# A change to a kernel

A Trainium2 kernel in raw Bass. Each change is traced through the code before it is run; then its result is given, and at the end why.

## The inputs

The reference program's inputs, by name, type and shape:

~~~text
x: float32 [128, 64, 128]
ctx_1024: float32 [128, 64, 128]
L0_attn_Wqkv: float32 [128, 3072]
L0_attn_Wo: float32 [1024, 128]
L0_attn_bo: float32 [128]
L0_xattn_Wq: float32 [128, 128]
L0_xattn_Wk: float32 [128, 128]
L0_xattn_Wv: float32 [128, 128]
L0_xattn_Wo: float32 [128, 128]
L0_ffn_gate_w: float32 [16, 128]
L0_ffn_gate_b: float32 [16]
L0_ffn_We1: float32 [16, 128, 64]
L0_ffn_be1: float32 [16, 64]
L0_ffn_We2: float32 [16, 64, 128]
L0_ffn_be2: float32 [16, 128]
L0_ffn_We3: float32 [16, 128, 64]
L0_ffn_be3: float32 [16, 64]
L0_ffn_ws1: float32 [128, 128]
L0_ffn_bs1: float32 [128]
L0_ffn_ws2: float32 [128, 128]
L0_ffn_bs2: float32 [128]
L0_ffn_ws3: float32 [128, 128]
L0_ffn_bs3: float32 [128]
~~~

## The kernel

This version passes the check below. Parts that the changes do not touch are left out, as marked.

~~~python
import numpy as np
import concourse.bass as bass
from concourse import mybir
from contextlib import ExitStack
def decoder_block(nc, x, ctx_in, Wqkv, Wo_a, bo, Wq, Wk, Wv, Wo_x, gate_w, gate_b,
                  We1, be1, We2, be2, We3, be3, ws1, bs1, ws2, bs2, ws3, bs3, out):
    fp32, bf16 = mybir.dt.float32, mybir.dt.bfloat16
    ALU, ACT, AX = mybir.AluOpType, mybir.ActivationFunctionType, mybir.AxisListType.X
    B, S, D = x.shape
    P = 128
    GB = 16
    GROUPS = B // GB
    TOK = GB * S
    T = TOK // P
    QT = 4
    Q = T // QT
    H, POOL, DH = 16, 8, 64
    HI = H * POOL
    XH, XC = 16, 8
    HALF = XH // 2
    E, EG, EI = 16, 4, 64
    EP = E // 2
    CH = 512
    CHUNKS = TOK // CH
    EPS = 1e-5
    AGENT_SCALE = DH ** -0.5 / (S // POOL)
    X_SCALE = XC ** -0.5
    MASKED = -1e9
    FAR, FARTHER = 1e30, 1e32
# ... lines 30 to 38 left out
    UNITS = CHUNKS * (EP + 1)
    PAIRED = [k for k in range(UNITS) if k % (EP + 1)]
    pair = [k % (EP + 1) - 1 if k % (EP + 1) else EP for k in range(UNITS)]
    RINGS = {"att": (att, 4),
# ... lines 43 to 55 left out
    with ExitStack() as ctx:
        def sb(name, shape, dt=fp32):
            return ctx.enter_context(nc.sbuf_tensor(name, shape, dt))
        def sem(name):
            return ctx.enter_context(nc.semaphore(name))
        KQ = sb("KQ", [P, 8, TOK])
        Kx, Qx = KQ[:, 0:4, :], KQ[:, 4:8, :]
        wqkv = KQ[:, 0:3, :].rearrange("p a n -> p (a n)")
        wT = KQ[:, 3:6, :].rearrange("p a (b n) -> p (a b) n", n=P)
        woa = KQ[:, 6:7, :].rearrange("p a (b n) -> p (a b) n", n=D)
        xw = KQ[:, 7, 0:512].rearrange("p (a n) -> p a n", n=D)
        gw = KQ[0:E, 7, 512:512 + D]
# ... lines 68 to 103 left out
        M = sb("M", [P, 2, GB, HI])
# ... lines 105 to 108 left out
        e2 = sb("e2", [P, Q, QT, HI])
        m2 = sb("m2", [P, QT * H])
        l2 = sb("l2", [P, QT * H])
        r2 = sb("r2", [P, QT * H])
        p1T = sb("p1T", [P, QT, 2, HI])
        p2T = sb("p2T", [P, TOK])
        PXUT = sb("PXUT", [P, 2, GB, HI])
        PX, UT = PXUT[:, 0], PXUT[:, 1]
        U = PX
        ctxT = sb("ctxT", [P, TOK])
        Vb = sb("Vb", [P, T, XH // 2, 2, 2 * XC])
        mx = sb("mx", [P, 4, HALF])
        lx = sb("lx", [P, 4, HALF])
        rx = sb("rx", [P, 4, HALF])
        PR = 2 * QT
        pr = PXUT[:].rearrange("p a b h -> p (a b h)").rearrange("p (k h s) -> p k h s", k=PR, s=S)
        pT = M[:, 0].rearrange("p b h -> p (b h)").rearrange("p (k j q) -> p k j q", k=4, q=P)
        On = sb("On", [P, 2, 2, P])
        TE = T * E
# ... lines 128 to 140 left out
        combsT = sb("combsT", [P, TOK], bf16)
        sil = sb("sil", [P, 2, CH])
        hid = sb("hid", [P, 2, CH])
        hT = sb("hT", [P, 2, CH])
        two = [ctx.enter_context(nc.psum_tensor(f"banks{k}", [P, 1024], fp32)) for k in range(4)]
        banks = [two[k // 2][:, 512 * (k % 2):512 * (k % 2) + 512] for k in range(8)]
        bank = {"att": banks[0:4], "h1": banks[4:5], "h3": banks[5:6], "c": banks[6:7], "y": banks[7:8],
                "pt": banks[4:6], "ol": banks[6:7], "yx": banks[7:8]}
        full = {(r, k): sem(f"{r}{k}_full") for r, (_, n) in RINGS.items() for k in range(n)}
        loaded_w, loaded_m, spread_wo = sem("loaded_w"), sem("loaded_m"), sem("spread_wo")
        const_step, consts, plane_ready = sem("const_step"), sem("consts"), sem("plane_ready")
        setup_ps, setup_cp = sem("setup_ps"), sem("setup_cp")
        x_loaded, c_loaded, xr_ready = sem("x_loaded"), sem("c_loaded"), sem("xr_ready")
        var_ready, rstd_ready, xn_ready, xnT_ready = (
            sem("var_ready"), sem("rstd_ready"), sem("xn_ready"), sem("xnT_ready"))
        var3_ready, rstd3_ready, xn3_ready, xnT3_ready = (
            sem("var3_ready"), sem("rstd3_ready"), sem("xn3_ready"), sem("xnT3_ready"))
        ctxT_ready, Kx_ready, V_ready = sem("ctxT_ready"), sem("Kx_ready"), sem("V_ready")
        pooled_ready, M_ready = sem("pooled_ready"), sem("M_ready")
        d1_ready, d2_ready, e1_ready, e2_ready = sem("d1_ready"), sem("d2_ready"), sem("e1_ready"), sem("e2_ready")
        p2_ready, p1T_ready, p2T_ready = sem("p2_ready"), sem("p1T_ready"), sem("p2T_ready")
        PX_ready, UT_ready, U_ready, attn_added = sem("PX_ready"), sem("UT_ready"), sem("U_ready"), sem("attn_added")
        Qx_ready, mx_ready, dx_ready, pr_ready = sem("Qx_ready"), sem("mx_ready"), sem("dx_ready"), sem("pr_ready")
        rx_ready, pn_ready, pT_ready = sem("rx_ready"), sem("pn_ready"), sem("pT_ready")
        On_ready, xattn_added = sem("On_ready"), sem("xattn_added")
        dg_ready, gex_ready, comb_ready, combT_ready = (
            sem("dg_ready"), sem("gex_ready"), sem("comb_ready"), sem("combT_ready"))
        sil_ready, hid_ready, hT_ready = sem("sil_ready"), sem("hid_ready"), sem("hT_ready")
        out_ready, stored = sem("out_ready"), sem("stored")
        vec_a, vec_e = sem("vec_a"), sem("vec_e")
        LINKS_A, LINKS_E = 44, 31
        read = {"gate": (dg_ready, 1, 0), "combS": (combT_ready, 3, 0), "combT_0": (combT_ready, 3, 1),
# ... lines 173 to 188 left out
        for k in range(UNITS):
            read[f"H1_{k}"] = (sil_ready, UNITS, k)
            if k in PAIRED:
                read |= {f"H3_{k}": (hid_ready, len(PAIRED), PAIRED.index(k)), f"C_{k}": (hT_ready, UNITS, k)}
            else:
                read[f"H3_{k}"] = (hT_ready, UNITS, k)
        block = ctx.enter_context(nc.Block())
        def ps(name):
            return bank[place[name][0]][place[name][1]]
        def wait_free(pe, g, name):
            ring, k, use, _, at = place[name]
            if use:
                signal, per, n = read[RINGS[ring][0][at - RINGS[ring][1]]]
                pe.wait_ge(signal, g * per + n + 1)
            elif ring == "yx":
                pe.wait_ge(out_ready, CHUNKS * g)
            elif ring == "att" and k % 2 == 0:
                pe.wait_ge(pr_ready, 2 * T * g)
        def wait_full(eng, g, name):
            ring, k, use, per, _ = place[name]
            eng.wait_ge(full[ring, k], g * per + use + 1)
        def fulled(name):
            return full[place[name][:2]]
        def run(eng, both):
            both(None, 0)
            with eng.Fori(0, GROUPS - 1) as e:
                both(e, e + 1)
            both(GROUPS - 1, None)
        SETUP = [("T", s) for s in range(3)] + [("W", s) for s in range(6)] + [("X", 0)]
        @block.sync
        def _(sp):
            sp.dma_start(wqkv, Wqkv).then_inc(loaded_w, 16)
            sp.dma_start(woa, Wo_a.rearrange("(b p) d -> p b d", p=P)).then_inc(loaded_w, 16)
            for n, w in enumerate((Wq, Wk, Wv, Wo_x)):
                sp.dma_start(xw[:, n, :], w).then_inc(loaded_w, 16)
            sp.dma_start(gw, gate_w).then_inc(loaded_w, 16)
            sp.dma_start(xin[:], x_v[0]).then_inc(x_loaded, 16)
            sp.dma_start(cin[:], c_v[0]).then_inc(c_loaded, 16)
            sp.dma_start(gb[:], gate_b.partition_broadcast(P)).then_inc(loaded_m, 16)
            sp.dma_start(bo_b[:], bo.partition_broadcast(P)).then_inc(loaded_m, 16)
            for w_sb, we, ws in ((w1, We1, ws1), (w3, We3, ws3)):
                sp.dma_start(w_sb[:, 0:E, :], we.rearrange("e d i -> d e i")).then_inc(loaded_m, 16)
                sp.dma_start(w_sb[:, E:E + 2, :], ws.rearrange("d (e i) -> d e i", i=EI)).then_inc(loaded_m, 16)
            sp.dma_start(w2[:, 0:EP, :], We2.rearrange("(p a) i d -> (a i) p d", a=2)).then_inc(loaded_m, 16)
            sp.dma_start(w2[:, EP, :], ws2).then_inc(loaded_m, 16)
            with nc.allow_non_contiguous_dma("biases, a column each, once"):
                for b_sb, be, bs in ((b1, be1, bs1), (b3, be3, bs3)):
                    sp.dma_start(b_sb[:, 0:EP], be.rearrange("(p a) i -> (a i) p", a=2)).then_inc(loaded_m, 16)
                    sp.dma_start(b_sb[:, EP:EP + 1], bs.rearrange("(p a) -> p a", a=1)).then_inc(loaded_m, 16)
            sp.wait_ge(consts, 1)
            sp.dma_start(b2x[0:E, :], be2).then_inc(loaded_m, 16)
            sp.dma_start(b2x[E:E + 1, :], bs2.rearrange("(a d) -> a d", a=1)).then_inc(loaded_m, 16)
            sp.wait_ge(consts, 3)
            sp.wait_ge(setup_cp, len(SETUP))
            for s in range(2):
                for b in range(2):
                    for gq in range(4):
                        sp.dma_start(woM[32 * gq + 16 * b:32 * gq + 16 * b + 16, s, b, :],
                                     xwT[64 * s + 16 * gq:64 * s + 16 * gq + 16, 3, :]).then_inc(spread_wo, 16)
            with sp.Fori(1, GROUPS) as g:
                sp.wait_ge(xr_ready, g)
                sp.dma_start(xin[:], x_v[bass.ds(g, 1)].rearrange("a p t d -> (a p) t d")).then_inc(x_loaded, 16)
                sp.wait_ge(ctxT_ready, 2 * g)
                sp.dma_start(cin[:], c_v[bass.ds(g, 1)].rearrange("a p t d -> (a p) t d")).then_inc(c_loaded, 16)
        @block.gpsimd
        def _(pool):
            steps = [0]
            def step(ins):
                steps[0] += 1
                ins.then_inc(const_step, 1)
                pool.wait_ge(const_step, steps[0])
            step(nc.gpsimd.memset(b2x[:], 0.0))
            nc.gpsimd.memset(mhalf[:], -0.5).then_inc(consts, 1)
            nc.gpsimd.memset(ident[:], 0.0)
            nc.gpsimd.memset(onehot3[:], 0.0)
            nc.gpsimd.memset(maskb[:], 0.0)
            nc.gpsimd.memset(beats[:], 0.0)
            step(nc.gpsimd.memset(planes[:], X_SCALE))
            step(nc.gpsimd.affine_select(out=ident[:], in_=ident[:], compare_op=ALU.not_equal, fill=1.0, base=0,
                                         pattern=[[-1, P]], channel_multiplier=1))
            nc.gpsimd.tensor_copy(identb[:], ident[:]).then_inc(consts, 1)
            nc.gpsimd.memset(woM[:], 0.0)
            nc.gpsimd.memset(p1T[:], 0.0)
            nc.gpsimd.memset(Vb[:], 0.0)
            nc.gpsimd.memset(xnT[:, TOK:TOK + S], 0.0)
            nc.gpsimd.memset(combs[:], 0.0)
            step(nc.gpsimd.memset(comb[:], 0.0))
            nc.gpsimd.memset(comb[:, :, E:E + 1], 1.0)
            nc.gpsimd.iota(down[:], pattern=[[-1, E]], base=E, channel_multiplier=0,
                           allow_small_or_imprecise_dtypes=True)
            for k in range(3):
                step(nc.gpsimd.affine_select(out=onehot3[:], in_=onehot3[:], compare_op=ALU.not_equal, fill=1.0,
                                             base=-E * k, pattern=[[-1, E]], channel_multiplier=1))
            step(nc.gpsimd.affine_select(out=planes[:], in_=planes[:], compare_op=ALU.is_ge, fill=0.0, base=0,
                                         pattern=[[-XC, 4], [-4 * XC, 4]], channel_multiplier=1))
            step(nc.gpsimd.affine_select(out=planes[:], in_=planes[:], compare_op=ALU.is_ge, fill=0.0, base=XC - 1,
                                         pattern=[[XC, 4], [4 * XC, 4]], channel_multiplier=-1))
            for r in range(2):
                rr = slice(64 * r, 64 * r + 64)
                step(nc.gpsimd.affine_select(out=maskb[rr], in_=maskb[rr], compare_op=ALU.is_ge, fill=MASKED, base=0,
                                             pattern=[[0, HALF], [-1, S]], channel_multiplier=1))
            step(nc.gpsimd.tensor_copy(spread[:].rearrange("r p a i -> r (p a) i"),
                                       onehot3[:].unsqueeze(2).to_broadcast([P, E, EI])))
            nc.gpsimd.memset(mhalf[:], -0.5).then_inc(consts, 1)
            pool.wait_ge(consts, 3)
            pool.wait_ge(setup_cp, len(SETUP))
            nc.gpsimd.memset(Qx, 0.0).then_inc(consts, 1)
            pool.wait_ge(loaded_m, 16 * 14)
            def store(e, c):
                pool.wait_ge(out_ready, CHUNKS * e + c + 1)
                dst = o_v[e] if isinstance(e, int) else o_v[bass.ds(e, 1)].rearrange("a p t d -> (a p) t d")
                pool.dma_start(dst[:, QT * c:QT * c + QT, :], xo[:, QT * c:QT * c + QT, :]).then_inc(stored, 16)
            def both(e, g):
                if g is not None:
                    pool.wait_ge(var_ready, 2 * g + 1)
                    nc.gpsimd.tensor_tensor(rstda[:], va[:], mhalf[:], ALU.pow).then_inc(rstd_ready, 1)
                if e is not None:
                    pool.wait_ge(var3_ready, e + 1)
                    nc.gpsimd.tensor_tensor(rstdb[:], vb[:], mhalf[:], ALU.pow).then_inc(rstd3_ready, 1)
                if g is not None:
                    pool.wait_ge(xn_ready, 2 * g + 1)
                    if e is not None:
                        pool.wait_ge(xattn_added, T * g)
                    nc.gpsimd.tensor_tensor(xr[:], xin[:], bo_b[:].unsqueeze(1).to_broadcast([P, T, D]),
                                            ALU.add).then_inc(xr_ready, 1)
                if e is not None:
                    store(e, 0)
                if g is not None:
                    pool.wait_ge(var_ready, 2 * g + 2)
                    nc.gpsimd.tensor_tensor(rstda[:], va[:], mhalf[:], ALU.pow).then_inc(rstd_ready, 1)
                if e is not None:
                    store(e, 1)
                if g is not None:
                    for k in range(2 * T):
                        pool.wait_ge(rx_ready, 2 * T * g + k + 1)
                        p = pr[:, k % PR]
                        nc.gpsimd.tensor_tensor(p, p, rx[:, k % 4].unsqueeze(2).to_broadcast([P, HALF, S]),
                                                ALU.mult).then_inc(pn_ready, 1)
            run(pool, both)
            pool.wait_ge(stored, 16 * CHUNKS * GROUPS)
        @block.tensor
        def _(pe):
            mm, turn_over = nc.tensor.matmul, nc.tensor.transpose
            pe.wait_ge(consts, 2)
            pe.wait_ge(loaded_w, 16 * 7)
            for n, (kind, s) in enumerate(SETUP):
                dst = two[n % 3]
                if n >= 3:
                    pe.wait_ge(setup_cp, n - 2)
                if kind == "T":
                    for k in range(8):
                        c0 = (8 * s + k) * P
                        last = turn_over(dst[:, P * k:P * k + P], wqkv[:, c0:c0 + P], ident[:])
                elif kind == "W":
                    if s == 0:
                        pe.wait_ge(setup_cp, 3)
                    for k in range(8):
                        h = 8 * (s % 2) + k
                        rr = slice(64 * (h % 2), 64 * (h % 2) + 64)
                        a = (wT[rr, h // 2, :], wT[rr, h // 2, :], wT[rr, 16 + h // 2, :])[s // 2]
                        b = (wT[rr, 8 + h // 2, :], wT[rr, h // 2, :], woa[rr, h // 2, :])[s // 2]
                        c0 = 512 * (h % 2) + P * (k // 2)
                        last = mm(dst[:, c0:c0 + P], a, b, start=True, stop=True)
                else:
                    for k in range(4):
                        turn_over(dst[:, P * k:P * k + P], xw[:, k, :], ident[:])
                    last = turn_over(dst[:, 512:512 + E], gw, ident[0:E, 0:E])
                last.then_inc(setup_ps, 1)
            pe.wait_ge(setup_cp, len(SETUP))
            pe.wait_ge(spread_wo, 16 * 16)
            pe.wait_ge(loaded_m, 16 * 14)
            pe.wait_ge(consts, 4)
            def four(g, name, src, n):
                wait_free(pe, g, name)
                for t in range(4):
                    last = turn_over(ps(name)[:, P * t:P * t + P], src[:, 4 * n + t, :], ident[:])
                last.then_inc(fulled(name), 1)
            def up(e, k):
                for ring, w in (("H1", w1), ("H3", w3)):
                    name = f"{ring}_{k}"
                    wait_free(pe, e, name)
                    mm(ps(name)[:], w[:, 2 * pair[k]:2 * pair[k] + 2, :],
                       xnT3[:, CH * (k // (EP + 1)):CH * (k // (EP + 1)) + CH], start=True,
                       stop=True).then_inc(fulled(name), 1)
            def weight(e, k):
                name = f"C_{k}"
                c = k // (EP + 1)
                wait_free(pe, e, name)
                mm(ps(name)[:], spread[:, pair[k], :, :], combsT[:, CH * c:CH * c + CH], start=True,
                   stop=True).then_inc(fulled(name), 1)
            def down_to(e, k):
                c, n = k // (EP + 1), k % (EP + 1)
                name = f"Y_{c}"
                if n == 0:
                    wait_free(pe, e, name)
                pe.wait_ge(hT_ready, UNITS * e + k + 1)
                for t in range(4):
                    mm(ps(name)[:, P * t:P * t + P], hT[:, k % 2, P * t:P * t + P], w2[:, pair[k], :],
                       start=(n == 0 and t == 0), stop=False, skip_group_check=True)
                if n == EP:
                    pe.wait_ge(combT_ready, 3 * e + 2 + c)
                    for t in range(4):
                        t0 = CH * c + P * t
                        last = mm(ps(name)[:, P * t:P * t + P], combT[:, t0:t0 + P], b2x[:],
                                  start=False, stop=True, skip_group_check=True)
                    last.then_inc(fulled(name), 1)
            def unit(e, k):
                if e is None:
                    return
                up(e, k)
                if k in PAIRED:
                    weight(e, k)
                if k == EP + 1:
                    four(e, "combT_0", comb, 0)
                if k:
                    down_to(e, k - 1)
                if k == EP + 1:
                    four(e, "combT_1", comb, 1)
            def scores_1(g, n):
                name = f"s1_{n}"
                wait_free(pe, g, name)
                if n == 0:
                    pe.wait_ge(M_ready, 8 * g + 4)
                for k in range(4):
                    b = 4 * n + k
                    last = mm(ps(name)[:, P * k:P * k + P], M[:, 0, b, :], xnT[:, S * b:S * b + P],
                              start=True, stop=True)
                last.then_inc(fulled(name), 1)
            def scores_2(g, q):
                name = f"s2_{q}"
                wait_free(pe, g, name)
                if q == 0:
                    pe.wait_ge(M_ready, 8 * g + 8)
                for k in range(8):
                    b, r = 8 * q + k, k % 2
                    last = mm(ps(name)[64 * r:64 * r + 64, P * (k // 2):P * (k // 2) + P],
                              xnT[:, S * b:S * b + S], M[:, 1, b, :], start=True, stop=True)
                last.then_inc(fulled(name), 1)
# ... lines 427 to 440 left out
            def pool_tokens(g, q):
                pe.wait_ge(p1T_ready, 2 * g + q + 1)
                for k in range(2):
                    name = f"PX_{2 * q + k}"
                    wait_free(pe, g, name)
                    for t in range(2):
                        last = mm(ps(name)[:, 256 * t:256 * t + 256], xn[:, 4 * q + 2 * k + t, :],
                                  p1T[:, 2 * k + t, :, :], start=True, stop=True)
                    last.then_inc(fulled(name), 1)
# ... lines 450 to 462 left out
            def turn(g, k):
                name = f"PT_{k}"
                wait_free(pe, g, name)
                pe.wait_ge(pn_ready, 2 * T * g + k + 1)
                src = pr[:, k % PR, :, :].rearrange("p h s -> p (h s)")
                for j in range(4):
                    last = turn_over(ps(name)[:, P * j:P * j + P], src[:, P * j:P * j + P], ident[:])
                last.then_inc(fulled(name), 1)
            def values(g, t):
                name = f"OL_{t}"
                wait_free(pe, g, name)
                for s in range(2):
                    pe.wait_ge(pT_ready, 2 * T * g + 2 * t + s + 1)
                    for gq in range(4):
                        j = 4 * s + gq
                        rr = slice(32 * gq, 32 * gq + 32)
                        p = pT[:, (2 * t + s) % 4, gq, :]
                        last = mm(ps(name)[rr, P * s:P * s + P], Vb[:, t, j, :, :].rearrange("p a c -> p (a c)"),
                                  p, start=True, stop=True, tile_position=(0, 32 * gq))
                last.then_inc(fulled(name), 1)
            def project(g, t):
                name = f"Yx_{t}"
                wait_free(pe, g, name)
                pe.wait_ge(On_ready, T * g + t + 1)
                for s in range(2):
                    for r in range(2):
                        last = mm(ps(name)[64 * r:64 * r + 64, 0:P], On[:, t % 2, s, 64 * r:64 * r + 64],
                                  woM[:, s, r, :], start=(s == 0), stop=(s == 1))
                last.then_inc(fulled(name), 1)
            def values_of(g, n):
                wait_free(pe, g, f"V_{n}")
                for k in range(4):
                    b = 4 * n + k
                    for r in range(2):
                        last = mm(ps(f"V_{n}")[64 * r:64 * r + 64, P * k:P * k + P],
                                  ctxT[:, S * b:S * b + S], xwT[:, 2, :], start=True, stop=True)
                last.then_inc(fulled(f"V_{n}"), 1)
            def keys_of(g, c):
                wait_free(pe, g, f"KT_{c}")
                mm(ps(f"KT_{c}")[:], xwT[:, 1, :], ctxT[:, 512 * c:512 * c + 512], start=True,
                   stop=True).then_inc(fulled(f"KT_{c}"), 1)
            def moments(g, n):
                A = A1 if n < 4 else A2
                wait_free_unless(g, f"M_{n}", "xnT1")
                for k in range(4):
                    last = mm(ps(f"M_{n}")[:, P * k:P * k + P], A[:, 4 * (n % 4) + k, :], pooled[:],
                              start=True, stop=True)
                last.then_inc(fulled(f"M_{n}"), 1)
            def both(e, g):
# ... lines 512 to 570 left out
                if g is not None:
# ... lines 572 to 584 left out
                    for n in range(4):
                        wait_free_unless(g, f"UT_{n}", "PX")
                        for k in range(4):
                            h = 4 * n + k
# ... lines 589 to 593 left out
                    for n in range(4):
                        wait_free_unless(g, f"U_{n}", "UT")
                        for k in range(4):
                            last = turn_over(ps(f"U_{n}")[:, P * k:P * k + P], UT[:, 4 * n + k, :], ident[:])
# ... lines 598 to 601 left out
                    for q in range(Q):
                        wait_free_unless(g, f"Ya_{q}", "U")
                        for k in range(8):
                            b, r = 8 * q + k, k % 2
                            last = mm(ps(f"Ya_{q}")[64 * r:64 * r + 64, P * (k // 2):P * (k // 2) + P],
                                      p2T[:, S * b:S * b + S], U[:, b, :], start=True, stop=True)
                        last.then_inc(fulled(f"Ya_{q}"), 1)
                else:
                    for k in range(4, 11):
                        unit(e, k)
# ... lines 612 to 618 left out
                if g is not None:
                    for c in range(2):
                        wait_free(pe, g, f"QT_{c}")
                        pe.wait_ge(xnT_ready, 4 * g + 3 + c)
                        mm(ps(f"QT_{c}")[:], xwT[:, 0, :], xnT[:, 512 * c:512 * c + 512], start=True,
                           stop=True).then_inc(fulled(f"QT_{c}"), 1)
                unit(e, 17)
                if e is not None:
                    down_to(e, 17)
                if g is not None:
                    pe.wait_ge(Kx_ready, 2 * g + 2)
                    pe.wait_ge(V_ready, 4 * g + 4)
                    pe.wait_ge(Qx_ready, 2 * g + 2)
                    for k in range(4):
                        scores(g, k)
                    for t in range(T):
                        for k in (2 * t, 2 * t + 1):
                            if t:
                                turn(g, k - 2)
# ... lines 638 to 643 left out
                    project(g, T - 2)
            def wait_free_unless(g, name, waited):
                before = att[place[name][4] - 4]
                if not before.startswith(waited + "_"):
                    wait_free(pe, g, name)
            run(pe, both)
        @block.scalar
        def _(act):
            cp = nc.scalar.copy
            for n, (kind, s) in enumerate(SETUP):
                act.wait_ge(setup_ps, n + 1)
                src = two[n % 3][:].rearrange("p (k d) -> p k d", d=P)
                if kind == "T":
                    cp(wT[:, 8 * s:8 * s + 8, :], src).then_inc(setup_cp, 1)
                elif kind == "W":
                    dst = (A1, A2, Wvo)[s // 2]
                    cp(dst[:, 8 * (s % 2):8 * (s % 2) + 8, :].rearrange("p (k r) d -> p r k d", r=2),
                       src.rearrange("p (r k) d -> p r k d", r=2)).then_inc(setup_cp, 1)
                else:
                    cp(xwT[:], src[:, 0:4, :])
                    cp(gwT[:], two[n % 3][:, 512:512 + E]).then_inc(setup_cp, 1)
            act.wait_ge(consts, 4)
            act.wait_ge(plane_ready, 1)
            act.wait_ge(loaded_m, 16 * 14)
            def moved(g, name, dst, ready, src=None):
                wait_full(act, g, name)
                cp(dst, ps(name)[:] if src is None else src).then_inc(ready, 1)
            def silu(e, k):
                if e is None:
                    return
                wait_full(act, e, f"H1_{k}")
                nc.scalar.activation(sil[:, k % 2, :], ps(f"H1_{k}")[:], ACT.Silu,
                                     bias=b1[:, pair[k]:pair[k] + 1]).then_inc(sil_ready, 1)
            def probs_moved(g, q):
                wait_full(act, g, f"p1T_{q}")
                src = ps(f"p1T_{q}")[:].rearrange("p (t h) -> p t h", h=HI)
                cp(p1T[0:64, :, 0, :], src[0:64])
                cp(p1T[64:128, :, 1, :], src[64:128]).then_inc(p1T_ready, 1)
                moved(g, f"p2T_{q}", p2T[:, 512 * q:512 * q + 512], p2T_ready)
            def PX_moved(g, q):
                for n in (2 * q, 2 * q + 1):
                    moved(g, f"PX_{n}", PX[:, 4 * n:4 * n + 4, :], PX_ready,
                          ps(f"PX_{n}")[:].rearrange("p (b h) -> p b h", h=HI))
            def K_moved(g, n):
                wait_full(act, g, f"KT_{n}")
                for j in range(4):
                    last = nc.scalar.activation(Kx[:, j, 512 * n:512 * n + 512], ps(f"KT_{n}")[:], ACT.Copy,
                                                scale=plane[:, j:j + 1])
                last.then_inc(Kx_ready, 1)
            def V_moved(g, n):
                wait_full(act, g, f"V_{n}")
                src = ps(f"V_{n}")[:].rearrange("p (t a j r c) -> p t a j r c", t=2, a=2, r=2, c=XC)
                for r in range(2):
                    rr = slice(64 * r, 64 * r + 64)
                    for t in range(2):
                        last = cp(Vb[rr, 2 * n + t, :, :, XC * r:XC * r + XC],
                                  src[rr, t, :, :, r, :].rearrange("p a j c -> p j a c"))
                last.then_inc(V_ready, 1)
            def M_moved(g, n):
                h0 = POOL * 4 * (n % 4)
                moved(g, f"M_{n}", M[:, n // 4, :, h0:h0 + 4 * POOL].rearrange("p b (h i) -> p h b i", i=POOL),
                      M_ready, ps(f"M_{n}")[:].rearrange("p (h b i) -> p h b i", b=GB, i=POOL))
            def PT_moved(g, t):
                for k in (2 * t, 2 * t + 1):
                    moved(g, f"PT_{k}", pT[:, k % 4], pT_ready, ps(f"PT_{k}")[:].rearrange("p (j q) -> p j q", q=P))
            def O_moved(g, t):
                moved(g, f"OL_{t}", On[:, t % 2].rearrange("p s q -> p (s q)"), On_ready, ps(f"OL_{t}")[:, 0:2 * P])
            def Q_moved(g, n):
                wait_full(act, g, f"QT_{n}")
                for q in range(4):
                    rr = slice(32 * q, 32 * q + 32)
                    last = cp(Qx[rr, q, 512 * n:512 * n + 512], ps(f"QT_{n}")[rr, :])
                last.then_inc(Qx_ready, 1)
            def both(e, g):
# ... lines 718 to 740 left out
                if e is not None:
                    act.wait_ge(dg_ready, e + 1)
                    nc.scalar.activation(gex[:], ga[:], ACT.Exp).then_inc(gex_ready, 1)
                if g is not None:
# ... lines 745 to 754 left out
                if g is not None:
                    for q in range(Q):
                        act.wait_ge(d1_ready, 4 * g + 2 * q + 2)
                        nc.scalar.activation(e1[:, q], e1[:, q], ACT.Exp, scale=AGENT_SCALE).then_inc(e1_ready, 1)
                        act.wait_ge(d2_ready, 2 * g + q + 1)
                        nc.scalar.activation(e2[:, q], e2[:, q], ACT.Exp, scale=AGENT_SCALE).then_inc(e2_ready, 1)
                silu(e, 5)
# ... lines 762 to 771 left out
                if g is not None:
                    for n in range(4):
                        h0 = POOL * 4 * n
                        moved(g, f"UT_{n}", UT[:, :, h0:h0 + 4 * POOL].rearrange("p b (h i) -> p h b i", i=POOL),
                              UT_ready, ps(f"UT_{n}")[:].rearrange("p (h b i) -> p h b i", b=GB, i=POOL))
                silu(e, 9)
                if e is not None:
                    for n in range(2):
                        moved(e, f"combT_{n}", combT[:, 512 * n:512 * n + 512], combT_ready)
                for k in range(10, 16):
                    silu(e, k)
                if g is not None:
                    for n in range(2):
                        moved(g, f"xnT2_{n}", xnT[:, 512 * n:512 * n + 512], xnT_ready)
                silu(e, 16)
                if g is not None:
                    Q_moved(g, 0)
                silu(e, 17)
                if g is not None:
                    Q_moved(g, 1)
                    for t in range(T + 1):
                        if t < T:
                            act.wait_ge(mx_ready, T * g + t + 1)
                            for h in range(HALF):
                                last = nc.scalar.activation(pr[:, 2 * t % PR, h, :], ps(f"S_{2 * t}")[:, S * h:S * h + S],
                                                            ACT.Exp, bias=mx[:, 2 * t % 4, h:h + 1])
                            last.then_inc(pr_ready, 1)
                            act.wait_ge(dx_ready, T * g + t + 1)
                            p = pr[:, (2 * t + 1) % PR]
                            nc.scalar.activation(p, p, ACT.Exp).then_inc(pr_ready, 1)
                        if t >= 2:
                            O_moved(g, t - 2)
                        if 1 <= t < T:
                            PT_moved(g, t - 1)
            run(act, both)
        @block.vector
        def _(dve):
            V = nc.vector
            dve.wait_ge(consts, 3)
            V.tensor_reduce(plane[:], planes[:], AX, ALU.add).then_inc(plane_ready, 1)
            dve.wait_ge(loaded_m, 16 * 14)
            links = {"a": 0, "e": 0}
            def link(ins, g, kind="a"):
                links[kind] += 1
                signal, per = (vec_a, LINKS_A) if kind == "a" else (vec_e, LINKS_E)
                ins.then_inc(signal, 1)
                dve.wait_ge(signal, per * g + links[kind])
            def norm(g, kind, src, var):
                mean, mean2, diff, diff2, sqd, sqd2, ve, _ = norms[kind]
                for t in range(T):
                    last = V.bn_stats(stats[kind][:, t, :], src[:, t, :])
                link(last, g, kind)
                even, odd = stats[kind][:, :, 0:3], stats[kind][:, :, 3:6]
# ... lines 825 to 830 left out
                V.scalar_tensor_tensor(ve[:], diff2[:], 0.25, sqd2[:], ALU.mult, ALU.add).then_inc(var, 1)
            def apply(kind, src, dst, rstd_r, count, ready):
                mean, rstd = norms[kind][0], norms[kind][7]
                dve.wait_ge(rstd_r, count)
                for t in range(T):
                    last = V.tensor_scalar(dst[:, t, :], src[:, t, :], mean[:, t:t + 1], rstd[:, t:t + 1],
                                           ALU.subtract, ALU.mult)
                last.then_inc(ready, 1)
            def gate_shift(e):
                wait_full(dve, e, "gate")
                lg = ps("gate")[:, 0:T * E].rearrange("p (t e) -> p t e", e=E)
                link(V.tensor_reduce(g1[:], lg, AX, ALU.max), e, "e")
                V.tensor_tensor(ga[:], lg, g1[:].unsqueeze(2).to_broadcast([P, T, E]),
                                ALU.subtract).then_inc(dg_ready, 1)
            def gate(e):
                def link_e(ins):
                    link(ins, e, "e")
                te = [P, T, E]
                dve.wait_ge(gex_ready, e + 1)
                link_e(V.tensor_reduce(g3[:], gex[:], AX, ALU.add))
                link_e(V.reciprocal(g2[:], g3[:]))
# ... lines 852 to 889 left out
            def hidden(e, k):
                if e is None:
                    return
                wait_full(dve, e, f"H3_{k}")
                dve.wait_ge(sil_ready, UNITS * e + k + 1)
                p = pair[k]
                if k not in PAIRED:
                    V.scalar_tensor_tensor(hT[:, k % 2, :], ps(f"H3_{k}")[:], b3[:, p:p + 1],
                                           sil[:, k % 2, :], ALU.add, ALU.mult).then_inc(hT_ready, 1)
                    return
                V.scalar_tensor_tensor(hid[:, k % 2, :], ps(f"H3_{k}")[:], b3[:, p:p + 1],
                                       sil[:, k % 2, :], ALU.add, ALU.mult).then_inc(hid_ready, 1)
                dve.wait_ge(hid_ready, len(PAIRED) * e + PAIRED.index(k) + 1)
                wait_full(dve, e, f"C_{k}")
                V.tensor_tensor(hT[:, k % 2, :], hid[:, k % 2, :], ps(f"C_{k}")[:], ALU.mult).then_inc(hT_ready, 1)
            def result(e, c):
                if e is None:
                    return
                wait_full(dve, e, f"Y_{c}")
                V.tensor_tensor(xo[:, 4 * c:4 * c + 4, :], xe[:, 4 * c:4 * c + 4, :],
                                ps(f"Y_{c}")[:].rearrange("p (t d) -> p t d", d=D), ALU.add).then_inc(out_ready, 1)
            def soften(g, q):
                for n in (2 * q, 2 * q + 1):
                    wait_full(dve, g, f"s1_{n}")
                    s1 = ps(f"s1_{n}")[:].rearrange("p (b s) -> p b s", s=P)[:, :, 0:S]
                    link(V.tensor_reduce(m1[:, n], s1, AX, ALU.max), g)
                    V.tensor_tensor(e1[:, q, 4 * (n % 2):4 * (n % 2) + 4], s1,
                                    m1[:, n].unsqueeze(2).to_broadcast([P, 4, S]), ALU.subtract).then_inc(d1_ready, 1)
                wait_full(dve, g, f"s2_{q}")
                s2 = ps(f"s2_{q}")[:].rearrange("p (k i) -> p k i", i=POOL)
                link(V.tensor_reduce(m2[:], s2, AX, ALU.max), g)
                V.tensor_tensor(e2[:, q].rearrange("p t (h i) -> p (t h) i", i=POOL), s2,
                                m2[:].unsqueeze(2).to_broadcast([P, QT * H, POOL]), ALU.subtract).then_inc(d2_ready, 1)
            def normalise_2(g, q):
                dve.wait_ge(e2_ready, 2 * g + q + 1)
                e2v = e2[:, q].rearrange("p t (h i) -> p (t h) i", i=POOL)
                link(V.tensor_reduce(l2[:], e2v, AX, ALU.add), g)
                link(V.reciprocal(r2[:], l2[:]), g)
                V.tensor_tensor(e2v, e2v, r2[:].unsqueeze(2).to_broadcast([P, QT * H, POOL]),
                                ALU.mult).then_inc(p2_ready, 1)
            def sums_1(g, q):
                dve.wait_ge(e1_ready, 2 * g + q + 1)
                link(V.tensor_reduce(l1[:], e1[:, q], AX, ALU.add), g)
                link(V.reciprocal(r1[:, 8 * q:8 * q + 8], l1[:]), g)
            def maxima(g, t):
                for k in (2 * t, 2 * t + 1):
                    wait_full(dve, g, f"S_{k}")
                    sv = ps(f"S_{k}")[:].rearrange("p (h s) -> p h s", s=S)
                    if k % 2 == 0:
                        V.tensor_reduce(mx[:, k % 4], sv, AX, ALU.max, negate=True).then_inc(mx_ready, 1)
                    else:
                        link(V.tensor_reduce(mx[:, k % 4], sv, AX, ALU.max), g)
                        V.tensor_tensor(pr[:, k % PR], sv, mx[:, k % 4].unsqueeze(2).to_broadcast([P, HALF, S]),
                                        ALU.subtract).then_inc(dx_ready, 1)
            def inverses(g, t):
                for k in (2 * t, 2 * t + 1):
                    dve.wait_ge(pr_ready, 2 * T * g + k + 1)
                    link(V.tensor_reduce(lx[:, k % 4], pr[:, k % PR], AX, ALU.add), g)
                    V.reciprocal(rx[:, k % 4], lx[:, k % 4]).then_inc(rx_ready, 1)
            def add_x(g, t):
                wait_full(dve, g, f"Yx_{t}")
                V.tensor_tensor(xe[:, t, :], xr[:, t, :], ps(f"Yx_{t}")[:, 0:P], ALU.add).then_inc(xattn_added, 1)
            def both(e, g):
# ... lines 953 to 955 left out
                if g is not None:
                    dve.wait_ge(x_loaded, 16 * g + 16)
                    norm(g, "a", xin, var_ready)
                if e is not None:
# ... lines 960 to 962 left out
                if e is not None:
                    add_x(e, T - 1)
                    dve.wait_ge(xattn_added, T * e + T)
                    norm(e, "e", xe, var3_ready)
                if g is not None:
                    dve.wait_ge(xnT_ready, 4 * g + 2)
                    V.tensor_reduce(pooled[:], xnT[:, 0:TOK].rearrange("p (k s) -> p k s", s=S // POOL), AX,
                                    ALU.add).then_inc(pooled_ready, 1)
# ... lines 971 to 978 left out
                if g is not None:
# ... lines 980 to 990 left out
                    for n in range(4):
                        wait_full(dve, g, f"U_{n}")
                        V.tensor_tensor(U[:, 4 * n:4 * n + 4, :], ps(f"U_{n}")[:].rearrange("p (b d) -> p b d", d=D),
                                        r1[:, 4 * n:4 * n + 4].unsqueeze(2).to_broadcast([P, 4, D]),
                                        ALU.mult).then_inc(U_ready, 1)
                    hidden(e, 10)
                    dve.wait_ge(xr_ready, g + 1)
                    for q in range(Q):
                        wait_full(dve, g, f"Ya_{q}")
                        V.tensor_tensor(xr[:, 4 * q:4 * q + 4, :], xr[:, 4 * q:4 * q + 4, :],
                                        ps(f"Ya_{q}")[:].rearrange("p (t d) -> p t d", d=D),
                                        ALU.add).then_inc(attn_added, 1)
                    dve.wait_ge(attn_added, 2 * g + 2)
                    norm(g, "a", xr, var_ready)
                    hidden(e, 11)
                    apply("a", xr, xn, rstd_ready, 2 * g + 2, xn_ready)
                else:
                    for k in range(4, 10):
                        hidden(e, k)
                    result(e, 0)
                    for k in range(10, 12):
                        hidden(e, k)
                for k in range(12, 18):
                    hidden(e, k)
                result(e, 1)
                if g is not None:
                    for t in range(T + 1):
                        if t >= 4:
                            add_x(g, t - 4)
                        if t < T:
                            maxima(g, t)
                        if t:
                            inverses(g, t - 1)
                    assert links["a"] == LINKS_A, links
                if e is not None:
                    dve.wait_ge(stored, 16 * CHUNKS * (e + 1))
                    assert links["e"] == LINKS_E, links
            run(dve, both)
_INS = ['x', 'ctx_1024', 'L0_attn_Wqkv', 'L0_attn_Wo', 'L0_attn_bo', 'L0_xattn_Wq', 'L0_xattn_Wk', 'L0_xattn_Wv',
        'L0_xattn_Wo', 'L0_ffn_gate_w', 'L0_ffn_gate_b', 'L0_ffn_We1', 'L0_ffn_be1', 'L0_ffn_We2', 'L0_ffn_be2',
        'L0_ffn_We3', 'L0_ffn_be3', 'L0_ffn_ws1', 'L0_ffn_bs1', 'L0_ffn_ws2', 'L0_ffn_bs2', 'L0_ffn_ws3', 'L0_ffn_bs3']
def kernel(**inputs):
# ... lines 1033 to 1036 left out
    for name in _INS:
        a = np.ascontiguousarray(inputs[name])
        arrays[f"in_{name}"] = a
        args.append(nc.dram_tensor(f"in_{name}", a.shape, mybir.dt.from_np(a.dtype), kind="ExternalInput").ap())
    out = nc.dram_tensor("out_x", arrays["in_x"].shape, mybir.dt.float32, kind="ExternalOutput").ap()
# ... lines 1042 to 1045 left out
~~~

## The check

Each version is built for the chip and then run in the instruction-level simulator with its race detector on. The run must end, and the outputs must be finite and agree with the reference within bounds. A version can fail by a data race, a semaphore race, a deadlock, NaN or inf, wrong values, a read of memory that it has not written, or a refusal by the build. The simulator fills memory that was never written with NaN and refuses most reads of bytes that still belong to an earlier tile. The race detector takes semaphore waits and drains, with what follows from them, as order. Queue order serves between TensorE's matmuls and transposes, except in the row-tile case below; on another engine it does not order a compute instruction's write after an earlier compute instruction's read, whatever the distance. It also counts as data races, when nothing orders them, two engines on one PSUM bank and 32-partition quadrant, reads included; two matmuls from different row tiles of one tiling mode into one bank and quadrant; and two Pool instructions in which different Q7 cores both read or both write the same 16 partitions, the cores being counted from each operand's start partition. A wait on an engine's compute instruction covers its earlier compute instructions. Most reads of SBUF or PSUM bytes last written under another tensor's name are refused, padding included.

## Change 1, to the kernel above

~~~diff
--- before.py
+++ after.py
@@ -115,6 +115,8 @@
         PXUT = sb("PXUT", [P, 2, GB, HI])
         PX, UT = PXUT[:, 0], PXUT[:, 1]
         U = PX
+        diag_q, diag_k = [X.rearrange("p b h -> p (b h)").rearrange("p (a c) -> p a c", c=2 * D) for X in (PX, UT)]
+        diag_o = M[:, 0].rearrange("p b h -> p (b h)").rearrange("p (a c) -> p a c", c=2 * D)
         ctxT = sb("ctxT", [P, TOK])
         Vb = sb("Vb", [P, T, XH // 2, 2, 2 * XC])
         mx = sb("mx", [P, 4, HALF])
@@ -147,7 +149,8 @@
         bank = {"att": banks[0:4], "h1": banks[4:5], "h3": banks[5:6], "c": banks[6:7], "y": banks[7:8],
                 "pt": banks[4:6], "ol": banks[6:7], "yx": banks[7:8]}
         full = {(r, k): sem(f"{r}{k}_full") for r, (_, n) in RINGS.items() for k in range(n)}
-        loaded_w, loaded_m, spread_wo = sem("loaded_w"), sem("loaded_m"), sem("spread_wo")
+        loaded_q, loaded_x, loaded_w, loaded_m = [sem(f"loaded_q{s}") for s in range(3)], sem("loaded_x"), sem("loaded_w"), sem("loaded_m")
+        diag_cleared, diag_ready, spread_wo = sem("diag_cleared"), sem("diag_ready"), sem("spread_wo")
         const_step, consts, plane_ready = sem("const_step"), sem("consts"), sem("plane_ready")
         setup_ps, setup_cp = sem("setup_ps"), sem("setup_cp")
         x_loaded, c_loaded, xr_ready = sem("x_loaded"), sem("c_loaded"), sem("xr_ready")
@@ -214,14 +217,12 @@
             with eng.Fori(0, GROUPS - 1) as e:
                 both(e, e + 1)
             both(GROUPS - 1, None)
-        SETUP = [("T", s) for s in range(3)] + [("W", s) for s in range(6)] + [("X", 0)]
+        SETUP = [("T", 0), ("X", 0), ("T", 1), ("T", 2)] + [("W", s) for s in range(6)]
         @block.sync
         def _(sp):
-            sp.dma_start(wqkv, Wqkv).then_inc(loaded_w, 16)
+            for s in range(3):
+                sp.dma_start(wqkv[:, 1024 * s:1024 * s + 1024], Wqkv[:, 1024 * s:1024 * s + 1024]).then_inc(loaded_q[s], 16)
             sp.dma_start(woa, Wo_a.rearrange("(b p) d -> p b d", p=P)).then_inc(loaded_w, 16)
-            for n, w in enumerate((Wq, Wk, Wv, Wo_x)):
-                sp.dma_start(xw[:, n, :], w).then_inc(loaded_w, 16)
-            sp.dma_start(gw, gate_w).then_inc(loaded_w, 16)
             sp.dma_start(xin[:], x_v[0]).then_inc(x_loaded, 16)
             sp.dma_start(cin[:], c_v[0]).then_inc(c_loaded, 16)
             sp.dma_start(gb[:], gate_b.partition_broadcast(P)).then_inc(loaded_m, 16)
@@ -239,7 +240,7 @@
             sp.dma_start(b2x[0:E, :], be2).then_inc(loaded_m, 16)
             sp.dma_start(b2x[E:E + 1, :], bs2.rearrange("(a d) -> a d", a=1)).then_inc(loaded_m, 16)
             sp.wait_ge(consts, 3)
-            sp.wait_ge(setup_cp, len(SETUP))
+            sp.wait_ge(setup_cp, 2)
             for s in range(2):
                 for b in range(2):
                     for gq in range(4):
@@ -291,9 +292,6 @@
                                        onehot3[:].unsqueeze(2).to_broadcast([P, E, EI])))
             nc.gpsimd.memset(mhalf[:], -0.5).then_inc(consts, 1)
             pool.wait_ge(consts, 3)
-            pool.wait_ge(setup_cp, len(SETUP))
-            nc.gpsimd.memset(Qx, 0.0).then_inc(consts, 1)
-            pool.wait_ge(loaded_m, 16 * 14)
             def store(e, c):
                 pool.wait_ge(out_ready, CHUNKS * e + c + 1)
                 dst = o_v[e] if isinstance(e, int) else o_v[bass.ds(e, 1)].rearrange("a p t d -> (a p) t d")
@@ -309,8 +307,13 @@
                     pool.wait_ge(xn_ready, 2 * g + 1)
                     if e is not None:
                         pool.wait_ge(xattn_added, T * g)
+                    else:
+                        pool.wait_ge(loaded_m, 16 * 14)
                     nc.gpsimd.tensor_tensor(xr[:], xin[:], bo_b[:].unsqueeze(1).to_broadcast([P, T, D]),
                                             ALU.add).then_inc(xr_ready, 1)
+                    if e is None:
+                        pool.wait_ge(setup_cp, len(SETUP))
+                        nc.gpsimd.memset(Qx, 0.0).then_inc(consts, 1)
                 if e is not None:
                     store(e, 0)
                 if g is not None:
@@ -330,34 +333,33 @@
         def _(pe):
             mm, turn_over = nc.tensor.matmul, nc.tensor.transpose
             pe.wait_ge(consts, 2)
-            pe.wait_ge(loaded_w, 16 * 7)
             for n, (kind, s) in enumerate(SETUP):
                 dst = two[n % 3]
                 if n >= 3:
                     pe.wait_ge(setup_cp, n - 2)
                 if kind == "T":
+                    pe.wait_ge(loaded_q[s], 16)
                     for k in range(8):
                         c0 = (8 * s + k) * P
                         last = turn_over(dst[:, P * k:P * k + P], wqkv[:, c0:c0 + P], ident[:])
                 elif kind == "W":
                     if s == 0:
-                        pe.wait_ge(setup_cp, 3)
-                    for k in range(8):
-                        h = 8 * (s % 2) + k
-                        rr = slice(64 * (h % 2), 64 * (h % 2) + 64)
-                        a = (wT[rr, h // 2, :], wT[rr, h // 2, :], wT[rr, 16 + h // 2, :])[s // 2]
-                        b = (wT[rr, 8 + h // 2, :], wT[rr, h // 2, :], woa[rr, h // 2, :])[s // 2]
-                        c0 = 512 * (h % 2) + P * (k // 2)
-                        last = mm(dst[:, c0:c0 + P], a, b, start=True, stop=True)
+                        pe.wait_ge(setup_cp, 4)
+                    if s == 4:
+                        pe.wait_ge(diag_ready, 2)
+                    for k in range(4):
+                        h2 = 4 * (s % 2) + k
+                        a = wT[:, (0, 0, 16)[s // 2] + h2, :]
+                        b = (diag_k, diag_q, diag_o)[s // 2][:, h2, :]
+                        last = mm(dst[:, 256 * k:256 * k + 256], a, b, start=True, stop=True)
                 else:
+                    pe.wait_ge(loaded_x, 16 * 5)
                     for k in range(4):
                         turn_over(dst[:, P * k:P * k + P], xw[:, k, :], ident[:])
                     last = turn_over(dst[:, 512:512 + E], gw, ident[0:E, 0:E])
                 last.then_inc(setup_ps, 1)
             pe.wait_ge(setup_cp, len(SETUP))
-            pe.wait_ge(spread_wo, 16 * 16)
-            pe.wait_ge(loaded_m, 16 * 14)
-            pe.wait_ge(consts, 4)
+            pe.wait_ge(consts, 3)
             def four(g, name, src, n):
                 wait_free(pe, g, name)
                 for t in range(4):
@@ -625,6 +627,9 @@
                 unit(e, 17)
                 if e is not None:
                     down_to(e, 17)
+                if e is None:
+                    pe.wait_ge(spread_wo, 16 * 16)
+                    pe.wait_ge(loaded_m, 16 * 14)
                 if g is not None:
                     pe.wait_ge(Kx_ready, 2 * g + 2)
                     pe.wait_ge(V_ready, 4 * g + 4)
@@ -650,21 +655,30 @@
         @block.scalar
         def _(act):
             cp = nc.scalar.copy
+            for n, w in enumerate((Wq, Wk, Wv, Wo_x)):
+                act.dma_start(xw[:, n, :], w).then_inc(loaded_x, 16)
+            act.dma_start(gw, gate_w).then_inc(loaded_x, 16)
             for n, (kind, s) in enumerate(SETUP):
                 act.wait_ge(setup_ps, n + 1)
                 src = two[n % 3][:].rearrange("p (k d) -> p k d", d=P)
                 if kind == "T":
-                    cp(wT[:, 8 * s:8 * s + 8, :], src).then_inc(setup_cp, 1)
+                    if s < 2:
+                        diag = (diag_q, diag_k)[s]
+                        if s == 0:
+                            act.wait_ge(diag_cleared, 1)
+                        for r in range(2):
+                            rr = slice(64 * r, 64 * r + 64)
+                            last = cp(diag[rr, :, P * r:P * r + P], src[rr])
+                    if s != 1:
+                        last = cp(wT[:, 8 * s:8 * s + 8, :], src)
+                    last.then_inc(setup_cp, 1)
                 elif kind == "W":
                     dst = (A1, A2, Wvo)[s // 2]
-                    cp(dst[:, 8 * (s % 2):8 * (s % 2) + 8, :].rearrange("p (k r) d -> p r k d", r=2),
-                       src.rearrange("p (r k) d -> p r k d", r=2)).then_inc(setup_cp, 1)
+                    cp(dst[:, 8 * (s % 2):8 * (s % 2) + 8, :], src).then_inc(setup_cp, 1)
                 else:
                     cp(xwT[:], src[:, 0:4, :])
                     cp(gwT[:], two[n % 3][:, 512:512 + E]).then_inc(setup_cp, 1)
-            act.wait_ge(consts, 4)
             act.wait_ge(plane_ready, 1)
-            act.wait_ge(loaded_m, 16 * 14)
             def moved(g, name, dst, ready, src=None):
                 wait_full(act, g, name)
                 cp(dst, ps(name)[:] if src is None else src).then_inc(ready, 1)
@@ -784,6 +798,9 @@
                     for n in range(2):
                         moved(g, f"xnT2_{n}", xnT[:, 512 * n:512 * n + 512], xnT_ready)
                 silu(e, 16)
+                if e is None:
+                    act.wait_ge(consts, 4)
+                    act.wait_ge(loaded_m, 16 * 14)
                 if g is not None:
                     Q_moved(g, 0)
                 silu(e, 17)
@@ -807,9 +824,15 @@
         @block.vector
         def _(dve):
             V = nc.vector
+            V.memset(PXUT[:], 0.0)
+            V.memset(diag_o, 0.0).then_inc(diag_cleared, 1)
+            dve.wait_ge(loaded_w, 16)
+            dve.wait_ge(diag_cleared, 1)
+            for r in range(2):
+                rr = slice(64 * r, 64 * r + 64)
+                V.tensor_copy(diag_o[rr, :, P * r:P * r + P], woa[rr]).then_inc(diag_ready, 1)
             dve.wait_ge(consts, 3)
             V.tensor_reduce(plane[:], planes[:], AX, ALU.add).then_inc(plane_ready, 1)
-            dve.wait_ge(loaded_m, 16 * 14)
             links = {"a": 0, "e": 0}
             def link(ins, g, kind="a"):
                 links[kind] += 1
@@ -1013,6 +1036,8 @@
                 for k in range(12, 18):
                     hidden(e, k)
                 result(e, 1)
+                if e is None:
+                    dve.wait_ge(loaded_m, 16 * 14)
                 if g is not None:
                     for t in range(T + 1):
                         if t >= 4:
~~~

### Trace

1. Hunks in order.
 - `diag_q, diag_k` view PX and UT (both in PXUT); `diag_o` views `M[:, 0]`. Each is [128, 8, 256].
 - New semaphores are `loaded_q` (three), `loaded_x`, `diag_cleared` and `diag_ready`. `loaded_w` now counts one DMA.
 - SETUP becomes T0, X, T1, T2, W0..W5.
 - SP loads wqkv in three column pieces. The xw and gw loads leave SP. SP's wait before the woM spread drops to `setup_cp` 2.
 - Pool: the Qx memset (KQ planes 4 to 7) and the `loaded_m` wait move into the first `both`, around the xr add.
 - PE: per-piece waits, 256-column W matmuls, `consts` 3 after setup, and `spread_wo` and `loaded_m` waits just before scores.
 - ACT: five DMAs, diagonal copies, plain W copies. The waits on `consts` 4 and `loaded_m` move to just before `Q_moved(g, 0)`.
 - DVE: memsets of PXUT and diag_o, then two copies of woa. The `loaded_m` wait moves behind `result(e, 1)`.

2. Shapes. `x` is [128, 64, 128], so S = 64 and D = 128, and with that TOK = 1024 and T = 8. PX is 16 x 128 = 2048 elements per partition, which is 8 x 256. `M[:, 0]` is the same. `diag[rr, :, P * r:P * r + P]` is [64, 8, 128], and `src[rr]` is [64, 8, 128]. The views agree, and the space does not grow.

3. Arithmetic of W. In the old code head h had rows 64*(h%2) of plane h//2, with result a.T @ b. In the new code `a` is all 128 rows of `wT[:, h2]`, and b holds rows 0–63 in columns 0–127 and rows 64–127 in columns 128–255, zeros elsewhere. The product is therefore [head 2*h2 | head 2*h2+1]. For s = 1, k = 2: h2 = 6, heads 12 and 13, columns 512–767. The old operand pairs q·k, q·q and v·woa match `(diag_k, diag_q, diag_o)` with `wT` bases 0, 0 and 16.

4. Does the changed copy keep head order? The old copy put source slot (r k) at 2k + r. The new source column is 256k + 128r, which is slot 2k + r, so `cp(dst[:, 8 * (s % 2):8 * (s % 2) + 8, :], src)` lands identically. Each 256-column output stays inside one 2 KiB bank. Two `start=True` groups share a bank, but the second clears only has_written bits, not data, as the Trainium skill's PSUM page says, and neither group accumulates later.

5. Are all operand bytes written? `wT` slots 8–15 are no longer filled (`if s != 1`). The reads are at 0..7 and 16..23 only, so no unwritten slot is read. DVE zeroes PXUT, then diag_o, whose increment covers both memsets. ACT waits `diag_cleared` 1 at T0, before its T0 and T1 diagonal writes. DVE waits `diag_cleared` and `loaded_w` 16 (the sole woa DMA) before copying. All go under the names PXUT, M and KQ. No hole remains.

6. Setup counts, by hand.
 - n=0: T0 in two[0], after `loaded_q[0]`.
 - n=1: X in two[1], after `loaded_x` 80, five DMAs of 16.
 - n=2: T1 in two[2].
 - n=3: T2 in two[0], after `setup_cp` 1, which is T0's last copy.
 - n=4: W0 in two[1], after `setup_cp` 2 and then 4, so diag_q, diag_k and both wT parts are complete.
 - n=5: two[2], after 3; n=6: two[0], after 4 (T2 is the fourth increment); n=7: two[1], after 5.
 - n=8 (s=4): two[2], after 6 and `diag_ready` 2, one per DVE copy.
 - n=9: two[0], after 7.
 ACT waits `setup_ps` n+1 each time. In T1 `last` is the second diagonal copy; in T0 and T2 it is the wT copy. No PSUM bank is read and written at once.

7. Deadlock in setup? DVE's memsets wait on nothing. ACT's DMAs stand in front of its first wait. DVE's woa wait is met by SP's fourth DMA. PE needs `consts` 2 from Pool, which waits on none of them up to there. SP's wait for `setup_cp` 2 follows all 14 `loaded_m` DMAs and is met by T0 and X. No cycle.

8. Does SP read xwT too early? With the new order the second increment is the gwT copy, issued after `cp(xwT[:], src[:, 0:4, :])`; a wait on a compute instruction covers earlier compute instructions of that engine. The woM zeros come before `consts` 3, which SP waits for. PE reads woM only in `project`. Its first-trip calls come after `pe.wait_ge(spread_wo, 16 * 16)`.

9. Qx memset. KQ planes 4 to 7 hold wT slots 8–23, woa, xw and gw. Pool waits `setup_cp` 10. The tenth follows `setup_ps` 10, hence all PE reads, and through `diag_ready` DVE's woa reads and its DMA; xw and gw DMAs follow through `loaded_x`. So every old reader and writer is ordered before the memset.

10. Does anyone touch Qx before the memset? ACT writes it in `Q_moved`, now behind `act.wait_ge(consts, 4)`. PE reads it in `scores` after `Qx_ready` 2, which carries that order on. Kx is planes 0 to 3: wqkv and wT 0–7, whose last readers precede `setup_ps` 10, on which ACT waited. Pool's memset needs `var_ready` 1, `xn_ready` 1, `loaded_m` and `setup_cp`, all reached without ACT's later wait, so this does not hang.

11. ACT without the early `consts` 4: it writes p1T, Vb and xnT, which Pool clears. `act.wait_ge(plane_ready, 1)` follows DVE's `dve.wait_ge(consts, 3)`, and the third increment comes after those memsets. PE takes `consts` 3 itself for spread, Vb zeros and the xnT tail. Closed.

12. `loaded_m` consumers: 2 + 4 + 2 + 4 + 2 = 14 DMAs, matching 16 * 14. `bo_b` is read by Pool in the xr add, right behind its wait. w1, w3, b1, b3, w2 and b2x serve e-work, and `up`, `silu` and `hidden` do nothing for `e is None`. PE, ACT and DVE each wait once before the first trip ends. The waits are emitted only when `e` is None, not in the Fori body or the tail. Parts of `both` and `gate` are left out; nothing is assumed of them.

13. Reuse of diag storage. ACT's `M_moved` and `PX_moved` overwrite M and PXUT after `setup_ps` 10, so PE's reads of the diagonals and DVE's copies are done. DVE's later writes to U come after full-waits on PE, whose setup reads precede. Nothing stays open.

14. Legality. DVE copies SBUF to SBUF at starts 0 and 64 with equal partitions. ACT reads PSUM at partition 64 and writes SBUF at 64. ACT may issue plain DMAs by hardware descriptor generation, as the Trainium skill's DMA page lists. The Pool operands all start at partition 0, so its cores stay on their own partitions.

15. Weighing. No step found a fault. The riskiest access is the late Qx memset over storage that setup still uses; `pool.wait_ge(setup_cp, len(SETUP))` closes it on one side and `act.wait_ge(consts, 4)` on the other. The diagonal products equal the old ones term by term. The forecast is that the run ends cleanly and agrees with the reference.

Verdict before the run: it passes the check (chance of passing: 88 in 100).

### Result

The version passed the check.

## Why change 1 passed

A near version failed with a semaphore race:

~~~text
SemaphoreRace: PE (I-323) waits for semaphore $112 loaded_q >= 16, which can be met by SP (I-52) (incremented it to 16) and also by SP (I-54) (incremented it to 48): on hardware the wait may pass after either.
~~~

From that version to this one:

~~~diff
--- before.py
+++ after.py
@@ -150,5 +150,5 @@
                 "pt": banks[4:6], "ol": banks[6:7], "yx": banks[7:8]}
         full = {(r, k): sem(f"{r}{k}_full") for r, (_, n) in RINGS.items() for k in range(n)}
-        loaded_q, loaded_x, loaded_w, loaded_m = sem("loaded_q"), sem("loaded_x"), sem("loaded_w"), sem("loaded_m")
+        loaded_q, loaded_x, loaded_w, loaded_m = [sem(f"loaded_q{s}") for s in range(3)], sem("loaded_x"), sem("loaded_w"), sem("loaded_m")
         diag_cleared, diag_ready, spread_wo = sem("diag_cleared"), sem("diag_ready"), sem("spread_wo")
         const_step, consts, plane_ready = sem("const_step"), sem("consts"), sem("plane_ready")
@@ -222,5 +222,5 @@
         def _(sp):
             for s in range(3):
-                sp.dma_start(wqkv[:, 1024 * s:1024 * s + 1024], Wqkv[:, 1024 * s:1024 * s + 1024]).then_inc(loaded_q, 16)
+                sp.dma_start(wqkv[:, 1024 * s:1024 * s + 1024], Wqkv[:, 1024 * s:1024 * s + 1024]).then_inc(loaded_q[s], 16)
             sp.dma_start(woa, Wo_a.rearrange("(b p) d -> p b d", p=P)).then_inc(loaded_w, 16)
             sp.dma_start(xin[:], x_v[0]).then_inc(x_loaded, 16)
@@ -339,5 +339,5 @@
                     pe.wait_ge(setup_cp, n - 2)
                 if kind == "T":
-                    pe.wait_ge(loaded_q, 16 * s + 16)
+                    pe.wait_ge(loaded_q[s], 16)
                     for k in range(8):
                         c0 = (8 * s + k) * P
~~~

Three DMAs, one per 1024-column piece of `wqkv`, can all be in flight while PE waits for piece 0, so this partial wait is the place that could most easily break. `pe.wait_ge(loaded_q[s], 16)` keeps it right: each semaphore counts exactly one DMA, so 16 means that piece has fully landed.

The near version put all three on one `loaded_q` and waited `16 * s + 16`. Its message names the T0 wait: `loaded_q >= 16` can be met by SP (I-52), which took it to 16, and also by SP (I-54), which took it to 48. Only the declaration, the `then_inc` and the PE wait differ.

The rule comes from the message and from the Trainium skill's page "DMA: Bandwidth & Descriptors", and they agree: DMAs in flight on one semaphore need not finish in order, and the increments of a later one can fill an earlier count. On a chip, PE could transpose a piece not yet landed; this was not run there.

The original waited once for the total, `pe.wait_ge(loaded_w, 16 * 7)`, which no partial count can meet. The other counters that several setup DMAs share also wait for totals: `loaded_x` for 16 * 5 = 80, `spread_wo` for 256 and `loaded_m` for 224. `loaded_w` now has one DMA, waited at 16.

The trace in hindsight. The forecast was right. Step 6 recorded the deciding waits, `loaded_q[0]` and the full 80 on `loaded_x`, but never asked whether the three piece loads could satisfy each other's counts, so the nearest risk was passed without a question. Step 12 is false in "`up`, `silu` and `hidden` do nothing for `e is None`": `up` has no such test, and it is `unit` that returns first. Step 14 is false in "The Pool operands all start at partition 0": that holds for the moved Qx memset and the xr add, but the second `maskb[rr]` starts at partition 64; the change does not touch it, and `step` waits for each of those instructions. The recounted setup waits (`n - 2`, the tenth `setup_cp`), the 14 `loaded_m` loads and the plane map of KQ agree with the code. The clean run settles, for the simulator, the late Qx memset that step 15 called riskiest. Step 12 left the unseen parts of `both` and `gate` unassumed.

To carry over. When one load is split into several DMAs and a consumer waits piece by piece, check that each partial wait has its own semaphore, or that every increment it does not count is ordered after the wait or after the increments it counts; without such an order, a semaphore shared by DMAs in flight together is sound only for a wait on their full total.
